# A change to a kernel

A Trainium2 kernel in raw Bass. Each change is traced through the code before it is run; then its result is given, and at the end why.

## The inputs

From the reference program:

~~~python
kernel_name = 'mk_decoder_preln_d1_seqx_r8_d09ab9'
~~~

The reference program's inputs, by name, type and shape:

~~~text
x: float32 [32, 64, 256]
ctx_512: float32 [32, 64, 64]
L0_attn_ln_q_g: float32 [256]
L0_attn_ln_q_b: float32 [256]
L0_attn_Wq: float32 [256, 256]
L0_attn_bq: float32 [256]
L0_attn_ln_kv_g: float32 [256]
L0_attn_ln_kv_b: float32 [256]
L0_attn_Wkv: float32 [256, 512]
L0_attn_bkv: float32 [512]
L0_attn_ln_h_g: float32 [16]
L0_attn_ln_h_b: float32 [16]
L0_attn_Wo: float32 [256, 256]
L0_attn_bo: float32 [256]
L0_xattn_Wq: float32 [2048, 256]
L0_xattn_w_kc_q: float32 [16, 128, 192]
L0_xattn_w_kc_kv: float32 [16, 128, 64]
L0_xattn_W_qr: float32 [16, 192, 64]
L0_xattn_W_kr: float32 [16, 64, 64]
L0_xattn_Wo: float32 [256, 2048]
L0_ffn_Wr: float32 [256, 8]
L0_ffn_Wg: float32 [8, 256, 256]
L0_ffn_Wu: float32 [8, 256, 256]
L0_ffn_Wd: float32 [8, 256, 256]
~~~

## The kernel

This version passes the check below. Parts that the changes do not touch are left out, as marked.

~~~python
from contextlib import ExitStack
import numpy as np
import concourse.bass as bass
from concourse import mybir
F32 = mybir.dt.float32
F32R = mybir.dt.float32r
I32 = mybir.dt.int32
U32 = mybir.dt.uint32
ALU = mybir.AluOpType
ACT = mybir.ActivationFunctionType
AX = mybir.AxisListType.X
EPS = 1e-5
B, S, D = 32, 64, 256
P = 128
NT = B * S // P
KD = D // P
H, HD = 16, 16
NP = H // 2
VW = 2 * HD + 2
XH, XK, XC, XQ = 16, 128, 64, 192
# ... lines 21 to 29 left out
def constants():
# ... lines 31 to 39 left out
    ang = ((p % S).astype(np.float32)[:, None] * f[None, :]).astype(np.float32).astype(np.float64)
# ... lines 41 to 44 left out
    a = np.repeat(angles(p % S, XC), 2, axis=1)
    c["kvc"] = np.cos(a)
    c["kvs"] = np.sin(a) * np.where(np.arange(XC) < XC // 2, -1.0, 1.0)
    a = np.repeat(angles(np.arange(S), XQ), 2, axis=1)
    t = np.zeros((P, 3, 4, S))
# ... lines 50 to 55 left out
    c["before"] = np.tile((i[None, :] < i[:, None]).astype(np.float64).reshape(1, -1), (P, 1))
# ... lines 57 to 63 left out
class Waits:
    def __init__(self, engine):
        self.engine, self.passed = engine, {}
    def wait_ge(self, sem, n):
        if n > self.passed.get(sem.name, 0):
            self.engine.wait_ge(sem, n)
            self.passed[sem.name] = n
class Space:
    def __init__(self, nc, start):
        self.nc, self.at = nc, start
# ... lines 74 to 110 left out
def decoder(nc, a, const_dram, const_at, out):
    with ExitStack() as ctx:
        ctx.enter_context(nc.allow_non_contiguous_dma(reason="small parameter vectors"))
        sem = lambda name: ctx.enter_context(nc.semaphore(name))
        banks = ctx.enter_context(nc.psum_tensor("bank", [P, 8 * 512], F32))
        bank = [banks[:, 512 * i:512 * i + 512] for i in range(8)]
# ... lines 117 to 128 left out
        ssb = [keep(f"ssb{i}", [P, 512]) for i in range(2)]
# ... lines 130 to 178 left out
        kvT = w2("kvT", [P, 8, XC])
# ... lines 180 to 193 left out
        before = s4("before", [P, 5, E])
# ... lines 195 to 213 left out
        row = s4("row", [1, sum(TILES)], I32)
        kept = Space(nc, s4.at)
        kvr = kept("kvr", [P, 8, XC])
# ... lines 217 to 219 left out
        qc = a2("qc", [P, NP, 512])
# ... lines 221 to 223 left out
        kvt = a2("kvt", [P, 8, XC])
# ... lines 225 to 235 left out
        wkv_s = s2("wkv_s", [P, XH, XC])
        woT = s2("woT", [P, 2, 4, D])
        whi = Space(nc, split_at)("whi", [P, E * WE], F32R)
        low = Space(nc, after_scores)
        wlo = low("wlo", [P, E * WE], F32R)
        wraw = Space(nc, after_scores)("wraw", [P, E * WE])
        s6 = Space(nc, keep.at + 4 * E * WE)
        xs = [s6(f"xs{i}", [P, D]) for i in range(4)]
        txh = [s6(f"txh{i}", [P, KD, P], F32R) for i in range(3)]
        txl = [s6(f"txl{i}", [P, KD, P], F32R) for i in range(3)]
        sg = [s6(f"sg{i}", [P, F]) for i in range(2)]
        gu = [s6(f"gu{i}", [P, F]) for i in range(2)]
        thh = [s6(f"thh{i}", [P, KF, P], F32R) for i in range(2)]
        thl = [s6(f"thl{i}", [P, KF, P], F32R) for i in range(2)]
        assert s6.at <= after_folds
        s7 = Space(nc, s4.at)
        ys = [s7(f"ys{i}", [P, D]) for i in range(4)]
        gb = [s7(f"gb{i}", [P, D]) for i in range(8)]
        assert s7.at <= after_scores
        slots = [nc.dram_tensor(f"slots{i}", (ROWS[i], D), F32, kind="Internal").ap() for i in range(2)]
        d_cst, d_x0, d_x1, d_w1, d_ln = sem("d_cst"), sem("d_x0"), sem("d_x1"), sem("d_w1"), sem("d_ln")
        d_brow, d_hcol, d_wo1, d_stage, d_keys, d_outs = sem("d_brow"), sem("d_hcol"), sem("d_wo1"), sem("d_stage"), sem("d_keys"), sem("d_outs")
        d_ctx, d_wr, d_out = sem("d_ctx"), sem("d_wr"), sem("d_out")
        d_wexp = [sem(f"d_wexp{i}") for i in range(E // 2)]
        d_fill, d_scat = sem("d_fill"), sem("d_scat")
        d_xs, d_ys, d_gb = ([sem(f"d_{n}{i}") for i in range(k)] for n, k in (("xs", 4), ("ys", 4), ("gb", 8)))
        s_phase = sem("phase")
        s_zero, s_ones = sem("vbd_zero"), sem("vbd_ones")
        s_bwide, s_w1, s_kcol, s_bias, s_crow, s_csplit = (
            sem("bwide_made"), sem("w1_split"), sem("kcol_made"), sem("bias_rows"), sem("crow_made"), sem("crow_split"))
        s_w1h, s_crh = sem("w1_high"), sem("crow_high")
        s_cvps, s_cvT, s_obps, s_borow = sem("value_bias_T"), sem("cvT_made"), sem("out_bias"), sem("borow_made")
        s_stat, s_mv, s_var, s_top, s_rstd, s_xhat = (
            sem("stat"), sem("mv"), sem("var"), sem("top"), sem("rstd"), sem("xhat"))
        s_xhatT, s_xth, s_xtl, s_hscale = sem("xhatT"), sem("xth"), sem("xtl"), sem("hscale_rows")
        s_qk, s_qkb, s_p01, s_p23, s_rot = sem("qk"), sem("qkb"), sem("p01"), sem("p23"), sem("rot")
        s_hsum, s_cent, s_sq, s_proj, s_val, s_hss, s_hvar = (
            sem("hsum"), sem("centred"), sem("sq"), sem("proj"), sem("values"), sem("hss"), sem("hvar"))
        s_newt, s_yn2, s_yn, s_ynT, s_keys = sem("newton"), sem("hscale"), sem("yn"), sem("ynT"), sem("keys")
        s_S, s_maxs, s_nmax, s_ex, s_exT, s_exs, s_av = (
            sem("S"), sem("maxs"), sem("nmax"), sem("ex"), sem("exT"), sem("exs"), sem("av"))
        s_rden, s_an, s_xb, s_anT, s_aT, s_po, s_resid = (
            sem("rden"), sem("an"), sem("xb"), sem("anT"), sem("aT"), sem("attn_out"), sem("resid"))
        s_kTp, s_kT, s_fps, s_fh, s_fold = (
            sem("keysT_ps"), sem("keysT"), sem("fold_ps"), sem("fold_high"), sem("fold_low"))
        s_oTp, s_oT, s_wpp, s_wp, s_wkp, s_wk = (
            sem("outsT_ps"), sem("outsT"), sem("out_fold_ps"), sem("out_fold"), sem("key_fold_ps"), sem("key_fold"))
        c_kvc, c_kvt, c_kvr, c_kvTp, c_kvT, c_rm0 = (
            sem("kv_c"), sem("kvt"), sem("kvr"), sem("kvT_ps"), sem("kvT"), sem("rope_first"))
        c_proj, c_rm, c_ropeG, c_ropeV, c_lat, c_qb = (
            sem("c_proj"), sem("c_rm"), sem("c_ropeG"), sem("c_ropeV"), sem("c_lat"), sem("c_qb"))
        c_sum, c_inv, c_exn, c_ctxv, c_cn, c_co, c_xc = (
            sem("c_sum"), sem("c_inv"), sem("c_exn"), sem("c_ctxv"), sem("c_norm"), sem("c_out"), sem("c_x"))
        w_hi, w_lo = sem("w_high"), sem("w_low")
        r_route, r_rstd, r_xhat, r_xT, r_xTs, r_log, r_exp, r_pos, r_table = (
            sem("route"), sem("r_rstd"), sem("r_xhat"), sem("r_xT"), sem("r_xTs"), sem("r_logits"), sem("r_exp"), sem("r_pos"),
            sem("r_table"))
        r_tab = sem("r_tab")
        t_xT, t_xh, t_xl, t_proj, t_silu, t_gu, t_hT, t_hh, t_hl, t_down, t_y, t_comb = (
            sem("t_xT"), sem("t_xhigh"), sem("t_xlow"), sem("t_proj"), sem("t_silu"), sem("t_gu"), sem("t_hT"), sem("t_hhigh"),
            sem("t_hlow"), sem("t_down"), sem("t_y"), sem("t_comb"))
        def part_of(i):
            return int(i >= FIRST[1])
        RUNS = {i: range(i, min(i + 8, FIRST[q] + TILES[q])) for q in range(2) for i in range(FIRST[q], FIRST[q] + TILES[q], 8)}
        def load_run(e, table, run, most):
            return nc.values_load_multi_w_load_instructions(
                table[0:1, run[0]:run[-1] + 1], engines=[e.engine], min_val=0, max_val=most,
                skip_runtime_bounds_check_because="the table's rows and experts are bounded by the shapes")[1]
        RK = 24
        ROUTE_AT = {"stats": 6, "norm": 7, "T": 9, "logits": 10, "max": 10, "exp": 11, "rank": 11, "pos": 12, "slots": 13}
        AHEAD = 6
        ROUTE_LAST = {"stats": 0, "norm": 2, "T": 4, "logits": 6, "max": 6, "exp": 8, "rank": 9, "pos": 13, "slots": 14}
        RANK_PARTS = 4
        COMBINE_AT = TILES[0] + 5
        def mm(e, o, l, r, start, stop):
            return e.matmul(o, l, r, start=start, stop=stop, skip_group_check=True)
        def mm3(e, o, lh, ll, rh, rl, start, stop):
            mm(e, o, lh, rh, start, False)
            mm(e, o, lh, rl, False, False)
            return mm(e, o, ll, rh, False, stop)
        def transposes(e, pairs):
            for o, i in pairs:
                last = e.transpose(o, i, ident)
            return last
        tile = lambda t, n=1: x[:, t * D:(t + n) * D]
        x3 = x[:, :].rearrange("p (t d) -> p t d", d=D)
        half_cols = lambda c: slice(256 * (c % 2), 256 * (c % 2) + 256)
        ln_tiles = lambda g: slice((0, 2, 8)[g], (2, 8, NT)[g])
        ln_group = lambda c: 0 if c == 0 else 1 if c < 4 else 2
        cols = lambda c, t: slice(256 * (c % 2) + t * P, 256 * (c % 2) + (t + 1) * P)
        wide = lambda v: v[:, :].rearrange("p (h o) -> p h o", o=1).broadcast_to([P, 64, HD])
        qk_pair = qkb[:, :, :].rearrange("p t (h f two) -> p (t h) f two", f=8, two=2)
        qk_even, qk_odd = qk_pair[:, :, :, 0], qk_pair[:, :, :, 1]
        rot_c = C("rotc").rearrange("p (o f) -> p o f", o=1).broadcast_to([P, 64, 8])
        rot_s = C("rots").rearrange("p (o f) -> p o f", o=1).broadcast_to([P, 64, 8])
        pv = [q[:, :].rearrange("p (h f) -> p h f", f=8) for q in prod]
# ... lines 332 to 338 stand in the diff
        def rope_banks(blk, n):
            if blk == 0 and n == 1:
                return bank[4], bank[5]
            if blk == 0 and n < 3:
                return bank[1], bank[3]
            pair = 0 if blk and n < AHEAD else 2 * ((n + 1) % 2)
            return bank[pair], bank[pair + 1]
        def score_banks(b):
            return (bank[2], bank[3]) if b % 2 else (bank[4], bank[5])
        def score_segments(b):
            first = 2 if b % 2 else 4
            both = banks[:, 512 * first:512 * first + 1024].rearrange("p (o m) -> p o m", o=2)
            return both[:, :, 0:256].rearrange("p o (n l) -> p o n l", l=64)
        def latent_banks(blk, g):
            return rope_banks(blk, 10) if g == 3 else (bank[4], bank[5])
        per_head = lambda v: v[:, :].rearrange("p (n o) -> p n o", o=1).broadcast_to([P, 8, 64])
        segments = lambda b: b[:, :].rearrange("p (n l) -> p n l", l=64)
        two_halves = lambda b: b[:, :].rearrange("p (k n) -> p k n", k=KD)
        heads = lambda v: v.rearrange("p (n w) -> p n w", w=VW)
        def rope_cols(v, hp):
            four = v[:, :, 4 * HQ * (hp // 2):4 * HQ * (hp // 2 + 1)]
            return four.rearrange("p t (j r q) -> p t j r q", j=3, r=2)[:, :, :, hp % 2, :]
        ON_V = (7, 11)
        NV = len(ON_V)
        def on_v(n):
            return sum(q <= n for q in ON_V)
        def wait_rope(w, blk, n):
            if n in ON_V:
                w.wait_ge(c_ropeV, NV * blk + on_v(n))
            else:
                w.wait_ge(c_ropeG, (12 - NV) * blk + n + 1 - on_v(n))
        def wait_rope_free(w, blk, n):
            if n >= 0:
                wait_rope(w, blk, n)
            elif blk:
                wait_rope(w, blk - 1, n + 12)
        def tensor(e):
            w = Waits(e)
            def bank0_free(name, c):
                w.wait_ge(s_xtl, in_front("xT", name, c) + in_front("fnT", name, c))
                w.wait_ge(s_keys, in_front("yT0", name, c) + in_front("yT1", name, c))
                w.wait_ge(s_aT, in_front("anT", name, c))
            def bank1_free(name, c):
                w.wait_ge(s_qkb, 2 * in_front("qk0", name, c) - 1)
# ... lines 383 to 396 left out
            def half_products(blk, n):
# ... lines 398 to 401 left out
                else:
                    w.wait_ge(s_xtl, 10)
                    w.wait_ge(s_fold, 16)
                    w.wait_ge(s_ex, 31 if n == 0 else 32)
# ... lines 406 to 411 left out
                if blk and n < AHEAD:
                    w.wait_ge(c_rm0, 12 * blk + n)
                elif blk and n == AHEAD:
                    w.wait_ge(s_ex, 32 + 8 * blk)
                elif blk and n == AHEAD + 1:
                    w.wait_ge(c_rm, 12 * blk + AHEAD)
                    w.wait_ge(c_xc, 4 * blk)
                else:
                    w.wait_ge(c_rm, 12 * blk + n - 1 if n > 1 else 0)
                for half in range(2):
                    if half and blk and n < AHEAD:
                        w.wait_ge(c_rm, 12 * blk + n)
                    elif half and blk == 0 and n == 3:
                        w.wait_ge(c_rm0, 3)
# ... lines 426 to 429 left out
            def queries_keys(c, t):
# ... lines 431 to 440 left out
                mm(e, o[:, :], onesr[0:1, :], crh[0:1, :], False, False)
                mm(e, o[:, :], onesr[0:1, :], crl[0:1, :], False, True).then_inc(s_qk, 1)
# ... lines 443 to 455 left out
            def scores(c, pair):
# ... lines 457 to 460 left out
                w.wait_ge(s_ex, 4 * c + 2 * pair)
                for q in range(4):
                    tt, half = divmod(q, 2)
                    for b in range(2 * half, 2 * half + 2):
                        for j in (2 * pair, 2 * pair + 1):
                            r, at = slice(32 * j, 32 * j + 32), 64 * (b % 2)
                            last = mm(e, bank[3 + j % 2][at:at + 64, q * P:(q + 1) * P], qT[p2][r, tt, b * 64:(b + 1) * 64], kbd[p2][r, tt, b, :], True, True)
                last.then_inc(s_S, 1)
            def weights_T(c, u):
                n = 4 * c + u
                w.wait_ge(s_ex, n + 1)
                w.wait_ge(s_exs, n)
                transposes(e, [(bank[5][:, q * P:(q + 1) * P], ex[u][:, q * P:(q + 1) * P]) for q in range(4)]).then_inc(s_exT, 1)
            def values(c, u):
# ... lines 475 to 479 left out
                for q in range(4):
                    tt, half = divmod(q, 2)
                    for b in range(2 * half, 2 * half + 2):
                        at, h = 64 * (b % 2), tt * 4 + u
                        last = mm(e, bank[6 + half][at:at + 64, h * VW:(h + 1) * VW], ssb[u % 2][:, q * P + at:q * P + at + 64],
# ... lines 485 to 491 left out
            def attention_out(c):
# ... lines 493 to 495 left out
                for t in range(2):
                    for k in range(KD):
                        last = mm(e, bank[2][:, t * 256:(t + 1) * 256], aT[:, k, t * P:(t + 1) * P], wo1[:, k, :], k == 0, k == KD - 1)
                last.then_inc(s_po, 1)
            def bias_rows():
                w.wait_ge(s_bwide, 1)
                w.wait_ge(d_w1, 32)
                for k in range(KD):
                    mm(e, bank[4][:, 0:D], bwide[:, 0, k, :], w1[:, k, 0:D], k == 0, k == KD - 1)
                for k in range(KD):
                    last = mm(e, bank[5][:, :], bwide[:, 1, k, :], w1[:, k, D:3 * D], k == 0, k == KD - 1)
# ... lines 507 to 510 left out
            def output_bias():
                w.wait_ge(s_cvT, 1)
                w.wait_ge(d_wo1, 16)
                for k in range(KD):
                    last = mm(e, bank[7][:, 0:D], cvT[:, k, :], wo1[:, k, :], k == 0, k == KD - 1)
                last.then_inc(s_obps, 1)
            def keys_T(n):
                w.wait_ge(d_keys, 48)
                bank2_free("kT", n)
                if n < 8:
                    for h in range(4):
                        last = e.transpose(bank[2][0:XC, h * HQ:(h + 1) * HQ], wqr_s[:, (n // 2) * 4 + h, n % 2, :], ident[0:HQ, 0:HQ])
                else:
                    for h in range(8):
                        last = e.transpose(bank[2][0:XC, h * 64:(h + 1) * 64], wkr_s[:, 8 * (n - 8) + h, :], ident[0:XC, 0:XC])
                last.then_inc(s_kTp, 1)
            def keys_fold(n):
                w.wait_ge(s_kT, 10)
                bank2_free("wk", n)
                for g8 in range(8):
                    cols = slice(XC * g8, XC * (g8 + 1))
                    keys = lambda h: wkrT[:, 4 * (g8 // 2) + h, :]
                    if n < 2:
                        for r in range(2):
                            h = 2 * r + n
                            last = mm(e, bank[2][64 * r:64 * r + 64, cols], wqrT[:, g8, HQ * h + 32 * n:HQ * h + 32 * n + 64], keys(h), True, True)
                    else:
                        for h in range(4):
                            lo = HQ * h + 64 * (1 - h % 2)
                            last = mm(e, bank[2][32 * h:32 * h + 32, cols], wqrT[:, g8, lo:lo + 32], keys(h), True, True)
                last.then_inc(s_wkp, 1)
            def queries_fold(hp, k):
                w.wait_ge(d_stage, 32)
                if k == 0:
                    bank1_free("qf0", hp)
                else:
                    bank2_free("qf1", hp)
                for g in range(2):
                    last = mm(e, bank[1 + k][:, 0:2 * XQ].rearrange("p (t g q) -> p g t q", t=2, g=2)[:, g, :, :],
                              wq_s[:, 2 * hp + g, k * P:(k + 1) * P], wkc_s[:, 2 * hp + g, :].rearrange("p (t q) -> p t q", t=2), True, True)
                last.then_inc(s_fps, 1)
            def outputs_T(n):
                w.wait_ge(d_outs, 32)
                w.wait_ge(s_oT, n)
                transposes(e, [(bank[3][:, (h * 2 + t) * P:(h * 2 + t + 1) * P], wo_s[:, t, (2 * n + h) * P:(2 * n + h + 1) * P])
                               for h in range(2) for t in range(2)]).then_inc(s_oTp, 1)
            def outputs_fold(g):
                w.wait_ge(s_crow, 1)
                w.wait_ge(s_oT, 2 * g + 2)
# ... lines 560 to 567 stand in the diff
                bank0_free("fnT", c)
                transposes(e, [(bank[0][:, k * 256 + t * P:k * 256 + (t + 1) * P], xhat[:, 2 * c + t, k * P:(k + 1) * P])
                               for k in range(KD) for t in range(2)]).then_inc(s_xhatT, 1)
            for name, c in in_order(("bias_rows", "xT", "qk0", "qk1", "val", "cv_T", "out_bias", "yT0", "yT1", "S0", "S1", "T0", "T1", "T2", "T3",
                                     "V0", "V1", "V2", "V3", "anT", "wo", "kT", "wk", "oT", "wp", "qf0", "qf1", "fnT", "P")):
                if name == "xT":
                    norm_T(c)
                elif name in ("qk0", "qk1"):
                    queries_keys(c, int(name[2]))
                elif name == "val":
                    project_values(c)
                elif name in ("yT0", "yT1"):
                    heads_T(c, int(name[2]))
                elif name in ("S0", "S1"):
                    scores(c, int(name[1]))
                elif name in ("T0", "T1", "T2", "T3"):
                    weights_T(c, int(name[1]))
                elif name in ("V0", "V1", "V2", "V3"):
                    values(c, int(name[1]))
                elif name == "anT":
                    attended_T(c)
                elif name == "wo":
                    attention_out(c)
                elif name == "bias_rows":
                    bias_rows()
                elif name == "cv_T":
                    values_bias_T()
                elif name == "out_bias":
                    output_bias()
                elif name == "kT":
                    keys_T(c)
                elif name in ("qf0", "qf1"):
                    queries_fold(c, int(name[2]))
                elif name == "wk":
                    keys_fold(c)
                elif name == "oT":
                    outputs_T(c)
                elif name == "wp":
                    outputs_fold(c)
                elif name == "P":
                    half_products(0, c)
                elif name == "fnT":
                    first_norm_T(c)
            def latents(blk, g):
                w.wait_ge(s_wk, 3)
                if g < 3:
                    w.wait_ge(c_qb, 8 * blk + 2 * g)
                    w.wait_ge(c_xc, 4 * blk - 1 if blk else 0)
                else:
                    w.wait_ge(c_rm, 12 * blk + 11)
                rounds = [(0, 0), (0, 1), (1, 0), (1, 1)]
                if g == 3:
                    rounds = rounds[2:] + rounds[:2]
                for n, (j, half) in enumerate(rounds):
                    for tile_n in ((1,) if j else (0, 2)):
                        wait_rope(w, blk, 3 * g + tile_n)
                    for r in range(2):
                        for c in range(2):
                            rows = slice(64 * r, 64 * r + 64)
                            last = mm(e, latent_banks(blk, g)[r][64 * c:64 * c + 64, :], wqk[rows, 2 * j + c, g, half, :],
                                      rope[(3 * g + (1 if j else 2 * c)) % 6][half][rows, :], n == 0, n == 3)
                last.then_inc(c_lat, 2)
            def context_T(blk):
                w.wait_ge(c_kvr, blk + 1)
                w.wait_ge(s_an, 8)
                w.wait_ge(s_exs, 32 + 8 * blk)
                for b in range(8):
                    for c in range(2):
                        last = mm(e, bank[6][64 * c:64 * c + 64, b * XC:(b + 1) * XC], kvr[0:64, b, :], ident[0:64, 0:64], True, True)
                last.then_inc(c_kvTp, 1)
            def cross_scores(blk, b):
                i = 8 * blk + b
                w.wait_ge(c_qb, 8 * blk + 6)
                w.wait_ge(c_kvT, blk + 1)
                w.wait_ge(s_ex, 32 + i - 1)
                for n2 in range(4):
                    if n2 == 3 or b:
                        w.wait_ge(c_qb, 8 * (blk + 1))
                    for odd in range(2):
                        rows = slice(64 * odd, 64 * odd + 64)
                        for c in range(2):
                            last = mm(e, score_banks(b)[odd][64 * c:64 * c + 64, 64 * n2:64 * n2 + 64], qc[rows, 2 * n2 + c, b * 64:(b + 1) * 64],
                                      kvT[rows, b, :], True, True)
                last.then_inc(s_S, 1)
            def cross_weights_T(blk, b):
                i = 8 * blk + b
                w.wait_ge(c_exn, i + 1)
                w.wait_ge(s_exs, 32 + i)
# ... lines 656 to 670 stand in the diff
                w.wait_ge(r_xTs, blk)
                w.wait_ge(s_xtl, 10 + 2 * blk + k)
# ... lines 673 to 686 stand in the diff
                    last.then_inc(c_co, 1)
            def route_T(b):
                w.wait_ge(r_xhat, b + 1)
                w.wait_ge(c_cn, 8 * (b + 1))
                w.wait_ge(s_exs, 32 + 8 * (b + 1))
                w.wait_ge(c_kvT, min(b + 2, 4))
                w.wait_ge(r_route, RK * b)
                for k in range(KD):
                    last = transposes(e, [(bank[6 + k][:, t * P:(t + 1) * P], mxhat[:, t, k * P:(k + 1) * P]) for t in range(4)])
                last.then_inc(r_xT, 1)
            def route_logits(b):
                w.wait_ge(r_xTs, b + 1)
                w.wait_ge(d_wr, 16)
                for t in range(4):
                    for k in range(KD):
                        last = mm(e, bank[7][:, t * E:(t + 1) * E], mxT[:, k, t * P:(t + 1) * P], wr[:, k, :], k == 0, k == KD - 1)
                last.then_inc(r_log, 1)
            def route_pos(b):
                w.wait_ge(r_route, RK * b + 17)
                if b < 3:
                    w.wait_ge(c_rm, min(12 * (b + 2) + AHEAD, 48))
                mm(e, pos_bank(b)[:, 32:64], C("tri"), chosen[:, :, :].rearrange("p t n -> p (t n)"), True, False)
                last = mm(e, pos_bank(b)[:, 32:64], C("ones"), before[:, 0:4, :].rearrange("p t n -> p (t n)"), False, True)
                if b >= 2:
                    last = mm(e, pos_bank(b)[:, 64:64 + E], C("ones"), before[:, 4, :], True, True)
                last.then_inc(r_pos, 1)
            def route_step(b, n, at=ROUTE_AT):
                if n == at["T"]:
                    route_T(b)
                elif n == at["logits"]:
                    route_logits(b)
                elif n == at["pos"]:
                    route_pos(b)
            for blk in range(4):
                for n in rope_tiles(blk):
                    if blk or n > 2:
                        half_products(blk, n)
                    if blk and n == AHEAD:
                        for part in range(2):
                            cross_out(blk - 1, 3, part)
                    if n == 7:
                        context_T(blk)
                    if blk:
                        route_step(blk - 1, n)
                    if n >= 10 and blk < 3:
                        norm_T(blk, n - 10)
                    if n in LAT_AT[blk]:
                        latents(blk, LAT_AT[blk][n])
                latents(blk, 3)
# ... lines 736 to 746 stand in the diff
                    if s < AHEAD - 1 and blk < 3:
                        half_products(blk + 1, s + 1)
                    if s >= 6:
                        cross_out(blk, OUT_AT[s - s % 2], s % 2)
            def x_T(i):
                w.wait_ge(d_xs[i % 4], 16 * (i // 4 + 1))
                w.wait_ge(c_xc, 13)
                w.wait_ge(t_xl, i)
                transposes(e, [(bank[0][:, k * P:(k + 1) * P], xs[i % 4][:, k * P:(k + 1) * P]) for k in range(KD)]).then_inc(t_xT, 1)
# ... lines 756 to 762 stand in the diff
                    last = mm3(e, bank[1 + i % 2][:, :], txh[i % 3][:, k, :], txl[i % 3][:, k, :], whi[:, cols], wlo[:, cols], k == 0, k == KD - 1)
                last.then_inc(t_proj, 1)
            def h_T(i):
                w.wait_ge(t_gu, i + 1)
                w.wait_ge(t_hl, i)
                w.wait_ge(c_xc, 16)
                transposes(e, [(bank[3][:, k * P:(k + 1) * P], gu[i % 2][:, k * P:(k + 1) * P]) for k in range(KF)]).then_inc(t_hT, 1)
            def down(i, at):
                w.wait_ge(t_hl, i + 1)
                w.wait_ge(t_y, i - 1)
                for k in range(KF):
                    cols = bass.ds(at + 2 * F * KD + D * k, D)
                    last = mm3(e, bank[4 + i % 2][:, 0:D], thh[i % 2][:, k, :], thl[i % 2][:, k, :], whi[:, cols], wlo[:, cols], k == 0, k == KF - 1)
                last.then_inc(t_down, 1)
            tiles = sum(TILES)
            at = {}
            x_T(0)
            for part in range(2):
                cross_out(3, 3, part)
            x_T(1)
            for i in range(tiles + 2):
                if i < tiles:
                    w.wait_ge(r_table, part_of(i) + 1)
                    if i in RUNS:
                        at.update(zip(RUNS[i], load_run(e, eoff, RUNS[i], (E - 1) * WE)))
                    gate_up(i, at[i])
                if 1 <= i <= tiles:
                    h_T(i - 1)
                if i >= 2:
                    down(i - 2, at[i - 2])
                if i + 2 < tiles:
                    x_T(i + 2)
                route_step(3, i, ROUTE_LAST)
            e.drain().then_inc(s_phase, 1)
        def vector(e):
            w = Waits(e)
            def norm_stats(g):
                at = ln_tiles(g)
                if g == 0:
                    w.wait_ge(d_x0, 16)
                else:
                    w.wait_ge(d_x1, 32)
                for t in range(at.start, at.stop):
# ... lines 806 to 882 left out
            def scores_max(c, u):
# ... lines 884 to 888 left out
                w.wait_ge(s_ex, n - 1)
# ... lines 890 to 969 left out
            def rope_products(blk, n):
# ... lines 971 to 974 left out
                for m, half, q in ((0, 0, 0), (3, 0, 3), (1, 1, 1), (2, 1, 2)):
                    w.wait_ge(c_proj, 24 * blk + 2 * n + 1 + half)
                    last = e.tensor_tensor(
                        m4[n % 2][m][:, :].rearrange("p (b s) -> p b s", s=S), products[half][:, :].rearrange("p (b s) -> p b s", s=S),
                        table[:, j, q, :].rearrange("p (o s) -> p o s", o=1).broadcast_to([P, 8, S]), ALU.mult)
                    if m == 3:
                        last.then_inc(c_rm0, 1)
                last.then_inc(c_rm, 1)
                if n in ON_V:
                    w.wait_ge(c_rm, 12 * blk + n + 1)
# ... lines 985 to 1034 left out
            def route_stats(b):
                w.wait_ge(c_xc, 4 * (b + 1))
# ... lines 1037 to 1040 left out
                w.wait_ge(r_route, RK * b + 1)
# ... lines 1042 to 1044 left out
                w.wait_ge(r_route, RK * b + 2)
# ... lines 1046 to 1053 left out
            def route_max(b):
# ... lines 1055 to 1057 left out
                w.wait_ge(r_route, RK * b + 4)
                e.tensor_tensor(ew[:, :, :], l3, per_tile(emax), ALU.subtract).then_inc(r_route, 1)
            def rank_compare(b):
# ... lines 1061 to 1063 left out
                at = RK * b
# ... lines 1065 to 1069 left out
            def rank_sum(b):
                at = RK * b
# ... lines 1072 to 1075 left out
            def rank_chosen(b):
                at = RK * b
# ... lines 1078 to 1093 left out
            def rank_shares(b):
                at = RK * b
# ... lines 1096 to 1102 left out
            def route_slots(b):
                at = RK * b
# ... lines 1105 to 1116 left out
            def route_count(b):
                w.wait_ge(r_route, RK * b + 23)
# ... lines 1119 to 1123 left out
            def table_ends(q):
                n, cap, at = TILES[q], CAP[q], 10 * q
                w.wait_ge(r_route, RK * PARTS_OF[q][1])
# ... lines 1127 to 1136 left out
            def table_rows(q):
                n, at = TILES[q], 10 * q
                mine = slice(FIRST[q], FIRST[q] + n)
# ... lines 1140 to 1168 left out
                    rank_shares(b)
                elif n == at["slots"]:
                    route_slots(b)
                    if b == 3:
                        return
                    if b < 2:
                        e.drain().then_inc(r_route, 1)
                    else:
                        route_count(b)
            def norm_stats(blk):
                nxt = blk + 1
                for t in range(4):
                    last = e.bn_stats(stat[:, t, :], tile(4 * nxt + t))
                last.then_inc(s_stat, 1)
                w.wait_ge(s_stat, 4 + blk + 1)
                for t in range(4):
                    last = e.bn_aggr(mv[:, t, :], stat[:, t, :])
                last.then_inc(s_mv, 1)
                w.wait_ge(s_mv, 4 + blk + 1)
                w.wait_ge(s_rstd, 4 + blk)
                e.tensor_scalar(small[:, 0:4], mv[:, 0:4, 1], EPS, None, ALU.add).then_inc(s_top, 1)
            def norm_vectors(blk):
                nxt = blk + 1
                w.wait_ge(s_rstd, 4 + blk + 1)
                w.wait_ge(s_xhatT, 10 + 2 * blk)
                for t in range(4):
                    last = e.tensor_scalar(xhat[:, t, :], tile(4 * nxt + t), mv[:, t, 0:1], rstd[:, t:t + 1], ALU.subtract, ALU.mult)
                last.then_inc(s_xhat, 1)
            def cross_max(blk, b):
                i = 8 * blk + b
                w.wait_ge(s_S, 16 + i + 1)
                w.wait_ge(s_nmax, 32 + i - 1)
                e.tensor_reduce(qmax[b % 2][:, :].rearrange("p (o n) -> p o n", o=2), score_segments(b), AX, ALU.max).then_inc(s_maxs, 1)
                w.wait_ge(s_maxs, 32 + i + 1)
                w.wait_ge(s_ex, 32 + i - 1)
                e.tensor_scalar(nmax[b % 2][:, :], qmax[b % 2][:, :], -1.0, None, ALU.mult).then_inc(s_nmax, 1)
            def cross_sum(blk, b):
                i = 8 * blk + b
                w.wait_ge(s_ex, 32 + i + 1)
                w.wait_ge(c_inv, i - 1)
                e.tensor_reduce(csum[b % 2][:, :], segments(ex[b % 4]), AX, ALU.add).then_inc(c_sum, 1)
                w.wait_ge(c_sum, i + 1)
                w.wait_ge(c_exn, i - 1)
                e.reciprocal(inv[b % 2][:, :], csum[b % 2][:, :]).then_inc(c_inv, 1)
# ... lines 1213 to 1219 stand in the diff
            def cross_out(blk, t):
                w.wait_ge(c_co, 4 * blk + t + 1)
                e.tensor_tensor(tile(4 * blk + t), out_bank(blk, t)[:, 0:D], tile(4 * blk + t), ALU.add).then_inc(c_xc, 1)
            def weights_low(n):
                at = slice(WE * n, WE * (n + 1))
                w.wait_ge(w_hi, n + 1)
                e.tensor_tensor(wlo[:, at], wraw[:, at], whi[:, at].bitcast(F32), ALU.subtract).then_inc(w_lo, 1)
            for blk in range(4):
                for n in rope_tiles(blk):
                    if blk or n > 2:
                        rope_products(blk, n)
                    if blk and n == AHEAD:
                        cross_out(blk - 1, 3)
                    if n == 7 and blk < 3:
                        norm_stats(blk)
                    if n == 8 and blk < 3:
                        norm_vectors(blk)
                    if n == 11 and blk < 3:
                        norm_T(blk, 1)
                    if blk:
                        route_step(blk - 1, n)
                    if n == 10 and blk < 3:
                        norm_T(blk, 0)
                    if blk == 3 and n in (9, 10):
                        weights_low(n - 9)
                for s in range(13):
                    if s < AHEAD and blk < 3:
                        rope_products(blk + 1, s)
                    if s < 8:
                        cross_max(blk, s)
                    if 1 <= s < 9:
                        cross_sum(blk, s - 1)
                    if 4 <= s < 12:
                        context_out(blk, s - 4)
                    if s - 2 in OUT_AT:
                        cross_out(blk, OUT_AT[s - 2])
                    if s == (6, 2)[blk == 3] and blk:
                        route_step(blk - 1, 13)
                    if blk == 3 and s == 8:
                        table(0)
                    if blk == 3 and 9 <= s < 13:
                        weights_low(s - 7)
            def x_low(i):
# ... lines 1263 to 1303 left out
        def scalar(e):
# ... lines 1305 to 1323 left out
            def values_diag(c):
# ... lines 1325 to 1327 left out
                for half in range(2):
                    r = slice(64 * half, 64 * half + 64)
                    for h2 in range(2):
                        to = vbd[c % 2][64 * h2:64 * h2 + 64, :, :].rearrange("p (t b) w -> p t b w", b=2)[:, :, half, :]
                        last = e.activation(
                            to.rearrange("p t (n w) -> p t n w", w=VW)[:, :, :, HD * h2:HD * h2 + HD],
                            bank[1][r, :].rearrange("p (t n h d) -> p t n h d", t=2, n=NP, h=2)[:, :, :, h2, :], ACT.Copy)
                last.then_inc(s_val, 1)
            def copy_heads(c, t):
# ... lines 1337 to 1343 left out
                for h2 in range(2):
                    last = e.activation(
                        kbd[p2][:, :, 2 * t:2 * t + 2, 64 * h2:64 * h2 + 64], bank[0][:, 256:512].rearrange("p (t b l) -> p t b l", t=2, b=2),
                        ACT.Identity, bias=kcol[:, h2, 1:2], scale=kcol[:, h2, 0:1])
                last.then_inc(s_keys, 1)
            def exponential(c, u):
# ... lines 1350 to 1355 left out
                last.then_inc(s_ex, 1)
            def copy_weights(c, u):
# ... lines 1358 to 1360 left out
                e.activation(ssb[u % 2][:, :], bank[5][:, :], ACT.Copy).then_inc(s_exs, 1)
# ... lines 1362 to 1399 left out
            def outputs_T(n):
                w.wait_ge(s_oTp, n + 1)
                w.wait_ge(s_wpp, n // 2 - 1)
                e.activation(woT[:, n // 2 % 2, 2 * (n % 2):2 * (n % 2) + 2, :], bank[3][:, :].rearrange("p (h n) -> p h n", h=2), ACT.Copy).then_inc(s_oT, 1)
# ... lines 1404 to 1438 left out
            def latents(blk, g):
                w.wait_ge(c_lat, 8 * blk + 2 * g + 2)
                w.wait_ge(c_co, 4 * blk)
                for pair in range(2):
                    e.activation(qc[:, 2 * g + pair, :], latent_banks(blk, g)[pair][:, :], ACT.Copy).then_inc(c_qb, 1)
            def context_T(blk):
                w.wait_ge(c_kvTp, blk + 1)
                w.wait_ge(s_S, 16 + 8 * blk)
                e.activation(kvT[:, :, :], bank[6][:, :].rearrange("p (b c) -> p b c", c=XC), ACT.Copy).then_inc(c_kvT, 1)
            def cross_exp(blk, b):
# ... lines 1449 to 1451 left out
                for odd in range(2):
                    for n in range(4):
                        last = e.activation(ex[b % 4][:, (2 * n + odd) * 64:(2 * n + odd + 1) * 64], score_banks(b)[odd][:, n * 64:(n + 1) * 64], ACT.Exp,
                                            bias=nmax[b % 2][:, 4 * odd + n:4 * odd + n + 1], scale=1.0)
                last.then_inc(s_ex, 1)
            def cross_weights_T(blk, b):
                i = 8 * blk + b
                w.wait_ge(s_exT, 32 + i + 1)
                w.wait_ge(c_ctxv, i - 1)
                e.activation(ssb[b % 2][:, :], bank[6][:, :], ACT.Copy).then_inc(s_exs, 1)
# ... lines 1462 to 1465 left out
            def weights_high(n):
                at = slice(WE * n, WE * (n + 1))
# ... lines 1468 to 1471 left out
            def route_step(b, n, at=ROUTE_AT):
# ... lines 1473 to 1478 left out
                elif n == at["exp"]:
                    w.wait_ge(r_route, RK * b + 5)
# ... lines 1481 to 1533 left out
        def gpsimd(e):
# ... lines 1535 to 1562 left out
            def context(blk):
# ... lines 1564 to 1566 left out
                w.wait_ge(c_ctxv, 8 * blk)
                e.tensor_tensor(kvr[:, :, :], ctxs[:, :, :], spread_over("kvc", 0, XC), ALU.mult).then_inc(c_kvc, 1)
                w.wait_ge(c_kvr, blk)
                e.tensor_tensor(kvt[:, :, 0:hc], ctxs[:, :, hc:XC], spread_over("kvs", 0, hc), ALU.mult)
                e.tensor_tensor(kvt[:, :, hc:XC], ctxs[:, :, 0:hc], spread_over("kvs", hc, XC), ALU.mult).then_inc(c_kvt, 1)
                w.wait_ge(c_kvc, blk + 1)
                w.wait_ge(c_kvt, blk + 1)
                e.tensor_tensor(kvr[:, :, :], kvr[:, :, :], kvt[:, :, :], ALU.add).then_inc(c_kvr, 1)
            def rope_sums(blk, n):
# ... lines 1576 to 1578 left out
                w.wait_ge(c_rm, 12 * blk + n + 1)
# ... lines 1580 to 1583 left out
            def route_step(b, n, at=ROUTE_AT):
                if n == at["stats"]:
                    w.wait_ge(r_route, RK * b + 3)
                    w.wait_ge(r_xhat, b)
                    e.tensor_tensor(mrstd[:, :], mvar[:, :], C("power")[:, 0:4], ALU.pow).then_inc(r_rstd, 1)
            def scatter(b, n):
                q = int(b == 3)
                t, k = divmod(n, 2)
                w.wait_ge(r_route, RK * b + 23)
# ... lines 1593 to 1600 left out
            for blk in range(4):
# ... lines 1602 to 1611 left out
                for s in range(13):
                    if 1 <= s < 9:
                        cross_normed(blk, s - 1)
                    if s < AHEAD and blk < 3:
# ... lines 1616 to 1639 left out
        def sync(e):
# ... lines 1641 to 1648 left out
            e.dma_start(wkv_s[:, :, :], a["L0_xattn_w_kc_kv"].rearrange("h k d -> k h d")).then_inc(d_outs, 16)
# ... lines 1650 to 1666 left out
            def context_load(blk):
                w.wait_ge(c_kvt, blk)
# ... lines 1669 to 1680 left out
            w.wait_ge(c_kvr, 4)
# ... lines 1682 to 1732 left out
def kernel(**inputs):
# ... lines 1734 to 1742 left out
    parts, at, n = [], {}, 0
    for name, c in constants().items():
        at[name] = (n, n + c.shape[1])
        n += c.shape[1]
        parts.append(c)
    at["_"] = n
    const = give("constants", np.ascontiguousarray(np.concatenate(parts, axis=1)))
    out = nc.dram_tensor("out", (B, S, D), F32, kind="ExternalOutput").ap()
    decoder(nc, aps, const, at, out)
    return run_bass_kernel_spmd(nc, [arrays], core_ids=[0]).results[0]["out"]
~~~

## The check

Each version is built for the chip and then run in the instruction-level simulator with its race detector on. The run must end, and the outputs must be finite and agree with the reference within bounds. A version can fail by a data race, a semaphore race, a deadlock, NaN or inf, wrong values, a read of memory that it has not written, or a refusal by the build. The simulator fills memory that was never written with NaN and refuses most reads of bytes that still belong to an earlier tile.

## Change 1, to the kernel above

~~~diff
--- before.py
+++ after.py
@@ -332,7 +332,8 @@
         yr_pair = [y[:, :, :].rearrange("p t (h f two) -> p (t h) f two", f=8, two=2) for y in yr]
         yr_head = [y[:, :, :].rearrange("p t (h d) -> p (t h) d", d=HD) for y in yr]
         rope_tiles = lambda blk: range(AHEAD if blk else 0, 12)
-        out_bank = lambda blk, t: bank[(0, 1, 4, 5 if blk == 3 else 0)[t]]
+        out_bank = lambda blk, t: bank[(0, 4, 5, 3)[t] if blk == 3 else (0, 4, 0, 0)[t]]
+        context_banks = lambda b: (bank[7], bank[1] if b > 2 else bank[7])
         OUT_AT = {6: 0, 8: 1, 10: 2}
         pos_bank = lambda b: bank[1] if b < 3 else bank[7]
         LAT_AT = [{4: 0, 7: 1, 11: 2}] + [{6: 0, 8: 1, 11: 2}] * 3
@@ -560,8 +561,8 @@
                 w.wait_ge(s_wp, g)
                 for q in range(2):
                     for h2 in range(2):
-                        h = 2 * q + h2
-                        last = mm(e, bank[4][64 * h2:64 * h2 + 64, q * D:(q + 1) * D], wkv_s[:, 4 * g + h, :], woT[:, g % 2, h, :], True, True)
+                        h, at = 2 * q + h2, 64 * (h2 ^ (g > 1))
+                        last = mm(e, bank[4][at:at + 64, q * D:(q + 1) * D], wkv_s[:, 4 * g + h, :], woT[:, g % 2, h, :], True, True)
                 last.then_inc(s_wpp, 1)
             def first_norm_T(c):
                 w.wait_ge(s_xhat, 9)
@@ -656,15 +657,21 @@
                 w.wait_ge(c_kvT, blk + 1)
                 w.wait_ge(s_xtl, 10 + 2 * min(blk + 1, 3))
                 transposes(e, [(bank[6][:, q * P:(q + 1) * P], ex[b % 4][:, q * P:(q + 1) * P]) for q in range(4)]).then_inc(s_exT, 1)
-            def contexts(blk, b):
+            def contexts(blk, b, parts=(0, 1)):
                 i = 8 * blk + b
                 w.wait_ge(s_exs, 32 + i + 1)
                 w.wait_ge(c_cn, i)
                 w.wait_ge(r_route, RK * (blk - 1) + 5 if blk else 0)
-                for odd in range(2):
-                    rows = slice(64 * odd, 64 * odd + 64)
-                    last = mm(e, bank[7][rows, :], kvr[rows, b, :], ssb[b % 2][rows, :], True, True)
-                last.then_inc(c_ctxv, 1)
+                if b > 2:
+                    w.wait_ge(c_rm, 12 * (blk + 1) + AHEAD if blk < 3 else 48)
+                    w.wait_ge(r_route, RK * blk)
+                for part in parts:
+                    for odd in range(2):
+                        rows, at = slice(64 * odd, 64 * odd + 64), 64 * (odd ^ part)
+                        last = mm(e, context_banks(b)[part][at:at + 64, 256 * part:256 * part + 256], kvr[rows, b, :],
+                                  ssb[b % 2][rows, 256 * part:256 * part + 256], True, True)
+                if 1 in parts:
+                    last.then_inc(c_ctxv, 1)
             def norm_T(blk, k):
                 w.wait_ge(s_xhat, 9 + blk + 1)
                 w.wait_ge(c_kvT, blk + 1)
@@ -673,14 +680,13 @@
                 transposes(e, [(bank[6][:, t * P:(t + 1) * P], xhat[:, t, k * P:(k + 1) * P]) for t in range(4)]).then_inc(s_xhatT, 1)
             def cross_out(blk, t, part):
                 w.wait_ge(c_cn, 8 * blk + 2 * t + 2)
-                w.wait_ge(s_ex, 32 + 8 * blk + 7 if t == 2 else 32)
-                w.wait_ge(r_route, RK * blk if t else 0)
-                if blk < 3:
-                    w.wait_ge(c_rm, 12 * (blk + 1) + AHEAD)
-                    w.wait_ge(c_xc, 4 * blk + 1 if t == 3 else 0)
-                else:
-                    w.wait_ge(c_rm, 48)
-                    w.wait_ge(s_ex, 64 if t == 3 else 32)
+                w.wait_ge(c_rm, 12 * (blk + 1) + AHEAD if blk < 3 else 48)
+                if t == 1 or (blk == 3 and t == 2):
+                    w.wait_ge(s_ex, 32 + 8 * blk + 7)
+                elif blk == 3 and t == 3:
+                    w.wait_ge(s_ex, 64)
+                elif t > 1:
+                    w.wait_ge(c_xc, 4 * blk + (1, 3)[t - 2])
                 for n in range(4 * NP // 8 * part, 4 * NP // 8 * (part + 1)):
                     last = mm(e, out_bank(blk, t)[:, 0:D], qc[:, n, t * P:(t + 1) * P], wop[:, n, :], n == 0, n == NP - 1)
                 if part:
@@ -736,11 +742,15 @@
                 if blk < 3:
                     half_products(blk + 1, 0)
                 for s in range(12):
+                    if 4 <= s < 7:
+                        contexts(blk, s - 4, (0,))
                     if 3 <= s < 11:
                         cross_weights_T(blk, s - 3)
                     if s < 8:
                         cross_scores(blk, s)
-                    if s >= 4:
+                    if 4 <= s < 7:
+                        contexts(blk, s - 4, (1,))
+                    elif s >= 7:
                         contexts(blk, s - 4)
                     if s == (5, 1)[blk == 3] and blk:
                         route_step(blk - 1, 12)
@@ -756,7 +766,7 @@
             def gate_up(i, at):
                 w.wait_ge(t_xl, i + 1)
                 w.wait_ge(t_gu, i - 1)
-                w.wait_ge(c_xc, min(14 + i, 15))
+                w.wait_ge(c_cn, 32)
                 w.wait_ge(w_lo, E)
                 for k in range(KD):
                     cols = bass.ds(at + 2 * F * k, 2 * F)
@@ -1213,7 +1223,13 @@
             def context_out(blk, b):
                 i = 8 * blk + b
                 w.wait_ge(c_ctxv, i + 1)
-                e.tensor_copy(qc[:, :, b * 64:(b + 1) * 64], bank[7][:, :].rearrange("p (n s) -> p n s", s=S)).then_inc(c_cn, 1)
+                if b > 2:
+                    for part in range(2):
+                        last = e.tensor_copy(qc[:, 4 * part:4 * part + 4, b * 64:(b + 1) * 64],
+                                             context_banks(b)[part][:, 256 * part:256 * part + 256].rearrange("p (n s) -> p n s", s=S))
+                    last.then_inc(c_cn, 1)
+                else:
+                    e.tensor_copy(qc[:, :, b * 64:(b + 1) * 64], bank[7][:, :].rearrange("p (n s) -> p n s", s=S)).then_inc(c_cn, 1)
             def norm_T(blk, k):
                 w.wait_ge(s_xth, 10 + 2 * blk + k + 1)
                 e.tensor_tensor(xtls[(blk + 1) % 2][:, k, :], bank[6][:, :], xths[(blk + 1) % 2][:, k, :].bitcast(F32), ALU.subtract).then_inc(s_xtl, 1)
~~~

### Trace

1. Hunks in order.
 - `out_bank`: block 3 uses banks 0, 4, 5, 3; other blocks use 0, 4, 0, 0. New `context_banks`: (7, 7) for b ≤ 2, (7, 1) for b > 2.
 - `outputs_fold`: for g > 1 the two 64-partition halves of bank 4 swap.
 - `contexts`: split into column halves; part 1 swaps output partitions; new waits on `c_rm` and `r_route` for b > 2; `c_ctxv` only with part 1.
 - `cross_out` (tensor): waits rewritten.
 - Tensor loop: part 0 moves ahead of the weight transposes for s = 4..6, part 1 stays after the scores.
 - `gate_up`: `c_xc` wait becomes `c_cn` 32.
 - `context_out`: two copies for b > 2.

2. Does the swapped data agree with the swapped weights? The fold puts head 4g+2q+h2 at columns q*D, so pair n = 2g+q. With `h2 ^ (g > 1)`, pairs 4..7 (g = 2, 3) hold odd heads in partitions 0:64. For contexts, `cross_scores` puts pair 2*n2+c in partition half c of score bank `odd`, and `cross_exp` puts it in column block (2*n2+odd)*64 of `ex`. The transpose of block q yields partition 64*odd+key and column q*128+64c+l, which is pair (2q+c). Columns 256:512 are pairs 4..7. Part 1 writes them at `64 * (odd ^ 1)`. Both sides swap for pairs 4..7 only, and `cross_out` contracts over all 128 partitions of `qc[:, n]` and `wop[:, n]`. The values agree. The copy from bank 4 to `wop` is not printed, but the diff leaves it alone.

3. Row tiles. Part 0 odd=1 reads rows 64:128 and writes partitions 64:128; part 1 odd=0 reads rows 0:64 and writes partitions 64:128. Can they meet in one bank? The Trainium skill's PSUM page says that TensorE writes from different row tiles of one tiling mode into one bank × quadrant collide.
 - b > 2: part 0 is in bank 7, part 1 in bank 1. They differ.
 - b ≤ 2: both are in bank 7. At s = 4, 5, 6 the order is part 0, `cross_weights_T` (3 ≤ s < 11 holds), `cross_scores`, part 1. The transposes take all 128 rows of `ex`, so they use every row tile between the two parts; the TensorE page says that matmuls start and complete in program order. Part 1 therefore starts after part 0 has left the array.
 - From part 1 of b to part 0 of b+1 stands `w.wait_ge(c_cn, i)`, after a Vector read that itself follows `c_ctxv`. Closed.

4. Is bank 7 whole when read for b ≤ 2? Each matmul is a lone start/stop write, so clearing bits costs nothing; data of columns 0:256 stays. `c_ctxv` rises once per b, on part 1's last matmul, and matmuls complete in order. `ssb[b % 2]` is rewritten for b+2 after `c_ctxv` ≥ i-1 with i = b+2, that is b+1 increments. Good.

5. Does early part 0 deadlock? At s=4, i=8*blk: it needs `s_exs` 33+8*blk, which `cross_weights_T(blk, 1)` needed before the scores anyway. `c_cn` 8*blk is from the prior block. At s=5 it needs `c_cn` 8*blk+1, Vector's s=4 trip: `cross_max(4)` (scores issued at tensor s=4), `rope_products(blk+1, 4)` (issued at tensor s=3), and context 0 (part 1 at tensor s=4). At s=6 the same one step on, with `rope_products(blk+1, 5)` fed from tensor s=4. None needs a later tensor instruction.

6. Bank 1 for contexts b = 3..7. Earlier users: rope products n < 6 of the next block, banks 0 and 1, freed by `c_rm` 12*(blk+1)+6, 48 in block 3. Vector gives it at s=5, and contexts 3 is at s=7. `route_pos(blk-1)` at s=5 (s=1 in block 3) writes bank 1; its readers end by `r_route` RK*blk, the same limit the old output in bank 1 used. Vector reaches that at s=6 (s=2), needing scores 6 and context 2, both issued at tensor s=6. The lines inside `route_slots` are left out, but Vector's in-order stream passes it before it needs context 3. Block 0 waits for `r_route` 0 and `c_rm` 18.
 Later users of bank 1: rope n=7 waits for `c_xc` 4*blk, which follows all context copies. `route_pos` and products n=0..5 come later still. In the experts, `gate_up(0)` uses bank 1 and waits for `c_cn` 32, the last copy. Bank 2 at i=1: its last scores (b=7) are exponentiated before context 7, so `c_cn` 32 covers it.

7. Output banks.
 - t=0, bank 0: `c_rm` frees the rope tiles; block blk-1's t=3 was read before rope n=7.
 - t=1, bank 4: last even scores are b=6, and `s_ex` 32+8*blk+7 means exps 0..6 done. Next writer is `latents(blk+1, 0)`, with `c_xc` 4*(blk+1)-1, so t=0..2 are read.
 - t=2, bank 0 for blk < 3: `c_xc` 4*blk+1 covers t=0, supplied at Vector s=8, whose context 4 is issued at tensor s=8. Tensor t=2 is at s=10, so no cycle.
 - t=3, bank 0: `c_xc` 4*blk+3, supplied at Vector s=12. Rope n=7 then waits for `c_xc` 4*(blk+1). Rope n=6 is in banks 2 and 3.
 - Block 3: t=2 in bank 5 waits for `s_ex` 63 (b=6 done); t=3 in bank 3 waits for 64 (b=7 done).

8. Expert start. `x_T(0)` writes bank 0 after `c_xc` 13, which is block 3's t=0. `h_T` writes bank 3 after `c_xc` 16, so t=3 is read. `down` in banks 4 and 5 waits for `t_hl`, downstream of `h_T`. `route_T(3)` uses banks 6 and 7 after `c_cn` 32. No unguarded bank remains.

9. `context_out` for b > 2: the first copy reads bank 7 columns 0:256 into pairs 0..3, the second bank 1 columns 256:512 into pairs 4..7. The increment is on the second; VectorE is a strict FIFO and the copies are independent, so `c_cn` covers both. Each copy has one PSUM input and an fp32 SBUF output, which is legal. Could `contexts(b+1)` overwrite either bank early? `c_cn` i guards both.

10. The removed waits have been replaced: `r_route` for t ≥ 1 protected bank 1, now done in `contexts`, and bank 0 never carries route data. The riskiest new access is part 1 in bank 7 for b ≤ 2, closed by the full-array transposes issued between the parts. The forecast is a pass, with small doubt for unprinted scalar and route lines.

Verdict before the run: it passes the check (chance of passing: 84 in 100).

### Result

The version failed with a data race.

~~~text
PsumBankConflict: PSUM bank conflict (core 0): PE WRITE(bank) and the earlier PE WRITE(bank) both use PSUM bank 7, partitions 64-95, and nothing orders them: the earlier instruction is PE instruction #1594 and engine PE is only synchronized with PE instructions through #1564. PSUM collision: two Tensor Engine matmuls from different row tiles (stationary operands at SBUF partitions 64 and 0, tiling mode 64x64) write the same PSUM bank quadrant (partitions 64-127 and 64-127) without ordering. The PE array runs different row tiles of one tiling mode concurrently; on trn2 this is NRT error 1004 (PSUM_COLLISION) at 4 or more fp32 columns per matmul and silently wrong sums at 1-2 columns.
Prior Instruction I-2063 :  PE Matmult out=[dt.float32@bank_set+265728:[[4096, 64], [1, 256]]] in=[dt.float32@ssb0_63_set+32768:[[512, 64], [1, 256]], dt.float32@kvr_156_set+32768:[[512, 64], [1, 64]]] start_tensor_calc=True stop_tensor_calc=True tile_size=(64, 64) tile_position=(64, 64) 
Current Instruction I-2086 :  PE Matmult out=[dt.float32@bank_set+265984:[[4096, 64], [1, 256]]] in=[dt.float32@ssb0_63_set+256:[[512, 64], [1, 256]], dt.float32@kvr_156_set:[[512, 64], [1, 64]]] start_tensor_calc=True stop_tensor_calc=True tile_size=(64, 64) tile_position=(0, 64) 
~~~

## Trying a fix

The message names two TensorE writes into bank 7. Instruction I-2063 reads rows 64:128 of `kvr` and `ssb0` and fills partitions 64-127: part 0, `odd` = 1. I-2086 reads rows 0:64 and fills the same partitions: part 1, `odd` = 0, moved there by `64 * (odd ^ part)`. Different columns do not separate them. Step 3 saw the pair but trusted the transposes between; queue order supplies no wait, and TensorE's synchronization reaches only #1564, before the earlier write #1594. Part 1's other waits repeat those of part 0.

For b ≤ 2, part 1 must wait for something completed after part 0. `cross_weights_T(blk, b + 1)` is issued between them and raises `s_exT` to 32+i+2, so that count serves without a new semaphore. For b > 2 the banks differ.

~~~diff
--- before.py
+++ after.py
@@ -666,4 +666,6 @@
                     w.wait_ge(c_rm, 12 * (blk + 1) + AHEAD if blk < 3 else 48)
                     w.wait_ge(r_route, RK * blk)
+                if 0 not in parts:
+                    w.wait_ge(s_exT, 32 + i + 2)
                 for part in parts:
                     for odd in range(2):
~~~

At s = 4..6 the transposes of b+1 follow part 0 in TensorE's order, so their completion puts part 0 behind the wait. The count is reached by instructions already issued, so the wait adds no cycle, and the next increment of `s_exT` comes after it. Both crossed pairs, partitions 0:64 and 64:128, are covered. The remaining risk is a second fault hidden behind this one, in the new output banks or in unprinted lines. Chance of passing: 85 in 100.

The patched version passed the check.

The run confirms that waiting for `s_exT` at 32+i+2 removes the conflict, and the check found no second fault behind it; the patched version was not run on a chip. It cures the fault: part 0 completes before the counted transposes. The wait covers those transposes as well, so part 1 can no longer overlap them or part 0. The column split and the new banks stay. No other printed place shows the slip.

## Why change 1 failed

Software must order TensorE writes from different row tiles of one tiling mode into one bank quadrant: the message says so, and so does the Trainium skill's PSUM page. To the race detector, the matmuls issued between the two parts are not such an order.

Before the change, in `contexts`, rows 0:64 always wrote partitions 0:64 and rows 64:128 wrote 64:128. No quadrant met two row tiles there, so no wait between the two matmuls was needed.

Whether a chip would collide with four transposes and sixteen score matmuls in between was not run.

The trace in hindsight. Step 3 went wrong. It found the right place and the right rule, then closed it with "Part 1 therefore starts after part 0 has left the array". The TensorE page says that matmuls start in order and end in order; that a later one starts after an earlier one has ended does not follow, and the same page describes different row tiles running concurrently. That the full-height transposes act as a fence was assumed.

Listing the waits after part 0 would have shown the gap: `c_exn`, `s_exs`, `c_kvT`, `s_xtl`, `c_qb`, `s_ex`, then part 1's own repeats, which `Waits` drops as already passed. None names an increment made by part 0 or by TensorE work after it. Some lines that feed them, such as the waits in `cross_exp`, are left out, so the print alone cannot exclude an indirect tie; the message does.

A count that serves was in view: `cross_weights_T` raises `s_exT` between the two parts, and the patched version waits for it.

Step 10 repeated the closure while naming this access the riskiest. The handover from part 1 to the next part 0, also in step 3, was sound: `w.wait_ge(c_cn, i)` orders it.

To carry over. When a change makes matmuls from different row tiles of one tiling mode write one PSUM bank quadrant, look for a semaphore wait that depends on the earlier write, or an explicit drain between the two; matmuls placed between them and in-order completion are not shown to order the pair.
